# A change to a kernel

A Trainium2 kernel in raw Bass. Each change is traced through the code before it is run; then its result is given, and at the end why.

## The inputs

The reference program's inputs, by name, type and shape:

~~~text
x: float32 [4, 1024, 512]
cond_2048: float32 [4, 1024]
cond_1024: float32 [4, 512]
L0_cond_norm1_g: float32 [512]
L0_cond_norm1_b: float32 [512]
L0_cond_norm2_g: float32 [512]
L0_cond_norm2_b: float32 [512]
L0_cond_Wx: float32 [1024, 512]
L0_cond_bx: float32 [1024]
L0_cond_Wz: float32 [1024, 512]
L0_cond_bz: float32 [1024]
L0_cond_Wf: float32 [512, 1024]
L0_cond_bf: float32 [512]
L0_cond_Wada: float32 [1536, 1024]
L0_cond_bada: float32 [1536]
L0_cond_Wc1: float32 [1024, 1024]
L0_cond_bc1: float32 [1024]
L0_cond_Wc2: float32 [1024, 1024]
L0_cond_bc2: float32 [1024]
L0_cond_Wdbc1: float32 [96, 1024]
L0_cond_Wdt1: float32 [1024, 64]
L0_cond_bdt1: float32 [1024]
L0_cond_Alog1: float32 [1024, 16]
L0_cond_Dp1: float32 [1024]
L0_cond_Wdbc2: float32 [96, 1024]
L0_cond_Wdt2: float32 [1024, 64]
L0_cond_bdt2: float32 [1024]
L0_cond_Alog2: float32 [1024, 16]
L0_cond_Dp2: float32 [1024]
~~~

## The kernel

This version passes the check below. Parts that the changes do not touch are left out, as marked.

~~~python
import math
import concourse.bass as bass
from concourse import mybir
from contextlib import ExitStack
fp32 = mybir.dt.float32
ALU = mybir.AluOpType
ACT = mybir.ActivationFunctionType
B, S, D, E, N, R = 4, 1024, 512, 1024, 16, 64
P = 128
TC = 512
NC = B * S // TC
DT = D // P
ET = E // P
KE = E // P
TB = TC // P
RD = R + 2 * N
LOW = -40.0
EPS = 1e-5
PA, PBZ, PZD, PDP, PBX, NP_ = 0, N, N + 1, N + 2, N + 3, N + 4
NU = 2 * B * ET
def setup_kernel(nc, t, scratch):
    with ExitStack() as ctx:
        def sb(name, shape):
            return ctx.enter_context(nc.sbuf_tensor(name, shape, fp32))
        def sem(name):
            return ctx.enter_context(nc.semaphore(name))
        ident, par = t["ident"], t["par_sb"]
        xn2 = sb("xn2", [P, NC * TB, D])
        wada = xn2[:, 0:24, :].rearrange("p a d -> p (a d)").rearrange("p (k m) -> p k m", k=KE)
# ... lines 30 to 53 left out
        ps = [ctx.enter_context(nc.psum_tensor(f"ps{i}", [P, TC], fp32)) for i in range(8)]
# ... lines 55 to 81 left out
        def fold_bank(f, h):
            return ps[(0, 4)[h] if f % 2 == 0 else (1, 2)[h]]
        def xn_tile(c, d):
            return xn2[:, TB * c:TB * (c + 1), d * P:(d + 1) * P]
        NF = 2 * ET
        FA = 2
        NORM_AT = (5, 6, 8, 9, 10, 12, 13, 14)
        TURN_AT = (6, 7, 9, 10, 11, 13, 14, 15)
        FP = ET + 1
        @block.sync
        def _(sp):
            sp.dma_start(ct[:], t["cT"]).then_inc(c_in, 16)
            sp.dma_start(bz[:, :, 0], t["bz"]).then_inc(bz_in, 16)
            def load_small():
                for n, src, m in ((0, "g1", 0), (1, "b1", 0), (2, "bada", 0), (3, "bada", 1), (6, "bada", 2)):
                    sp.dma_start(rows[:, n, :], t[src][m * D:(m + 1) * D].partition_broadcast(B)).then_inc(rows_in, 16)
                sp.dma_start(wdbc[:], t["wdbcT"]).then_inc(fold_in, 16)
                sp.dma_start(par[:], t["par"]).then_inc(fold_in, 16)
                for n, name in enumerate(("g2", "b2")):
                    sp.dma_start(cols[:, n, :], t[name]).then_inc(cols_in, 16)
                sp.dma_start(bfb[:], t["bf"].partition_broadcast(P)).then_inc(cols_in, 16)
            def gain_round_trip():
                sp.wait_ge(row_step, 5)
                sp.dma_start(scratch["gs"], rows[:, 4:6, :]).then_inc(gs_out, 16)
                sp.wait_ge(gs_out, 16)
                sp.dma_start(gs[:].rearrange("p b m d -> p (b m d)"),
                             scratch["gs"].rearrange("b m d -> (b m d)").partition_broadcast(P)).then_inc(gs_in, 16)
            def store_tokens(c):
                sp.wait_ge(xnt_ready, DT * (c + 1))
                for d in range(DT):
                    sp.dma_start(scratch["xn"][c, :, d, :].rearrange("p (j t) -> p j t", j=TB),
                                 xn_tile(c, d)).then_inc(xnt_first[c] if c < 2 else xnt_out, 16)
            def store_folded(g):
                sp.wait_ge(wczt_ready, g + 1)
                sp.dma_start(scratch["wz"][g], wczt[:, g % 2, :]).then_inc(wcz_out[g % 2], 16)
            def store_projection(d, c):
                sp.wait_ge(dbo_ready[d], c + 1)
                sp.dma_start(scratch["dl"][d, c], dbo[0:R, d, :]).then_inc(dbo_out[d], 16)
                sp.dma_start(scratch["bc"][d, c // 2, :, c % 2 * TC:(c % 2 + 1) * TC],
                             dbo[R:RD, d, :]).then_inc(dbo_out[d], 16)
            def load_first_units():
                sp.wait_ge(wcz_out[0], 16)
                sp.dma_start(wz0[:], scratch["wz"][0]).then_inc(wz0_in, 16)
                for k in range(2):
                    sp.dma_start(wdt[:, k, :], t["wdtT"][k]).then_inc(wdt_in[k], 16)
            def load_first_products():
                sp.wait_ge(dbo_out[0], 64)
                sp.wait_ge(ones_ready, 1)
                for h in range(2):
                    sp.dma_start(dl[0:R, h * TC:(h + 1) * TC], scratch["dl"][0, h]).then_inc(dl_in, 16)
                sp.dma_start(dl[R:R + N, :], scratch["bc"][0, 0, 0:N, :]).then_inc(dl_in, 16)
                for i in range(BR):
                    sp.dma_start(bst[:, i, :], scratch["bc"][0, 0, POOLED[i], :].partition_broadcast(P)).then_inc(b_in[i], 16)
            for f in range(NF):
# ... lines 136 to 140 left out
                if f in (1, 2):
                    half = slice((f - 1) * KE // 2, f * KE // 2)
                    sp.dma_start(wada[:, half, :], t["wadaT"][:, half, :]).then_inc(wada_in, 16)
                if f == FA + 1:
                    gain_round_trip()
# ... lines 146 to 174 left out
        def _(pool):
# ... lines 176 to 189 left out
            for c in range(NC):
                k = c % 2
                for half in range(2):
                    pool.wait_ge(ve_ready, 2 * c + half + 1)
                    if half == 1 and c > 0:
                        pool.wait_ge(n2_ready, TB * c)
                    nc.gpsimd.tensor_tensor(rs[:, half, :], ve[:], mhalf[:], ALU.pow).then_inc(rs_ready, 1)
                pool.wait_ge(x1_ready, TB * c + TB)
                if c > 0:
# ... lines 199 to 209 left out
        def _(act):
            for j in range(2):
                half = slice(j * KE // 2, (j + 1) * KE // 2)
                act.dma_start(wz[:, half, 0:D], t["Wz"][:, half, :]).then_inc(wz_in[j], 16)
            nc.scalar.preload_act_table_set("natural_log_exp_and_others")
            act.wait_ge(bz_in, 16)
            nc.scalar.activation(wz[:, :, D:D + 1], bz[:], ACT.Copy).then_inc(bz_ready, 1)
            act.wait_ge(cc_step, 1)
            nc.scalar.activation(cc[:], cc[:], ACT.Exp, scale=-1.0).then_inc(cc_step, 1)
            act.wait_ge(cc_step, 2)
            nc.scalar.activation(cc[:], cc[:], ACT.Ln, bias=1.0).then_inc(cc_step, 1)
            act.wait_ge(cc_step, 3)
            nc.scalar.activation(cc[:], cc[:], ACT.Exp, scale=-1.0).then_inc(cc_step, 1)
            act.wait_ge(fold_in, 32)
            nc.scalar.activation(par[:, :, :, PA:PA + N].rearrange("p a e n -> p (a e) n"),
                                 par[:, :, :, PA:PA + N].rearrange("p a e n -> p (a e) n"),
                                 ACT.Exp).then_inc(par_ready, 1)
            act.wait_ge(cols_in, 48)
            def transposed_tokens(c):
                for d in range(DT):
                    act.wait_ge(xnt_mm, DT * c + d + 1)
                    nc.scalar.activation(xn_tile(c, d), ps[7][:].rearrange("p (j t) -> p j t", j=TB), ACT.Identity,
                                         scale=cols[:, 0, d:d + 1], bias=cols[:, 1, d:d + 1]).then_inc(xnt_ready, 1)
            def normalised(c):
                act.wait_ge(off_ready, c + 1)
                if c == 0:
                    act.wait_ge(ada_mm, 3)
                for j in range(TB):
                    nc.scalar.activation(xn2[:, TB * c + j, :], xin[:, c % 2, j, :], ACT.Identity, scale=rs[:, 1, j:j + 1],
                                         bias=off[:, j:j + 1]).then_inc(n2_ready, 1)
            for f in range(NF + 1):
# ... lines 241 to 244 left out
                if f < NF:
# ... lines 246 to 251 left out
                    if f == 0:
                        act.wait_ge(fold_in, 32)
                    bcz = par[:, f // ET, f % ET, PBZ:PBZ + 1]
                    nc.scalar.activation(bcz, fold_bank(f, 1)[:, TC // 2:TC // 2 + 1], ACT.Identity,
                                         bias=bcz).then_inc(bcz_ready, 1)
                if f >= 1:
# ... lines 258 to 267 left out
                if FP <= f < FP + 2:
                    c = f - FP
                    act.wait_ge(dbc_mm[0], c + 1)
                    if c >= 1:
                        act.wait_ge(dbo_out[0], 32 * c)
                    nc.scalar.activation(dbo[:, 0, :], ps[5][0:RD, :], ACT.Identity,
                                         bias=dbias[:, 0:1]).then_inc(dbo_ready[0], 1)
        @block.vector
        def _(dve):
# ... lines 277 to 280 left out
            dve.wait_ge(par_ready, 1)
            nc.vector.tensor_scalar(par[:, :, :, PA:PA + N].rearrange("p a e n -> p (a e) n"),
                                    par[:, :, :, PA:PA + N].rearrange("p a e n -> p (a e) n"),
                                    -1.0, None, ALU.mult).then_inc(par_ready, 1)
            dve.wait_ge(ada_mm, 2)
# ... lines 286 to 299 left out
            def normalise(c):
                b, k = c // 2, c % 2
                for half in range(2):
                    for j in range(TB):
                        if half == 0 and j == 0:
                            dve.wait_ge(x_in[k], 16 * (b + 1))
                        if half == 1:
                            dve.wait_ge(x1_ready, TB * c + j + 1)
                        nc.vector.bn_stats(st[:, j, :], xin[:, k, j, :]).then_inc(stats_step, 1)
                    dve.wait_ge(stats_step, 16 * c + 8 * half + TB)
                    nc.vector.memset(pad[:], 0.0)
                    for j in range(TB):
                        nc.vector.bn_aggr(mv[:, j, :], st[:, j, :]).then_inc(stats_step, 1)
                    dve.wait_ge(stats_step, 16 * c + 8 * half + 8)
                    if c > 0 or half > 0:
                        dve.wait_ge(rs_ready, 2 * c + half)
                    nc.vector.tensor_scalar(ve[:], mv[:, :, 1], EPS, None, ALU.add).then_inc(ve_ready, 1)
                    if half == 0:
                        for j in range(TB):
                            nc.vector.scalar_tensor_tensor(out=xin[:, k, j, :], in0=xin[:, k, j, :], scalar=mv[:, j, 0:1],
# ... lines 320 to 337 left out
            dve.wait_ge(bcz_ready, NF)
            nc.vector.tensor_scalar(par[:, 0, :, PBX], par[:, 0, :, PBX], -LOW, None, ALU.add).then_inc(par_ready, 1)
            nc.vector.tensor_tensor(par[:, :, :, PZD], par[:, :, :, PBZ], par[:, :, :, PDP],
                                    ALU.mult).then_inc(par_ready, 1)
            for c in range(2):
# ... lines 343 to 348 left out
        def _(pe):
# ... lines 350 to 362 left out
            def transposed(f):
# ... lines 364 to 377 left out
                last = nc.tensor.matmul(ps[5 + d][0:RD, DT * RD:DT * RD + 1], wdbc[:, d, e, :],
                                        par[:, d, e, PBZ:PBZ + 1], start=False, stop=(e == ET - 1),
                                        skip_group_check=True)
                last.then_inc(wczt_mm, 1)
            def transpose_tokens(c, d):
                pe.wait_ge(n2_ready, TB * (c + 1))
                if c + d > 0:
                    pe.wait_ge(xnt_ready, DT * c + d)
                for j in range(TB):
                    last = nc.tensor.matmul(ps[7][:, j * P:(j + 1) * P], xn2[:, TB * c + j, d * P:(d + 1) * P],
                                            ident[:], start=True, stop=True, is_transpose=True)
                last.then_inc(xnt_mm, 1)
            def project(d, c, bank):
                for k in range(DT):
                    last = nc.tensor.matmul(bank[0:RD, :], wproj[:, d, k, :], xn_tile(c, k),
                                            start=(k == 0), stop=(k == DT - 1))
                last.then_inc(dbc_mm[d], 1)
# ... lines 395 to 436 left out
KINDS = "EVAVEVAPAVAPAPAV"
SCALE_STEPS = {0: ((2, 0), (2, 1)), 3: ((6, 0),), 5: ((6, 1),), 6: ((8, 0),), 7: ((8, 1),), 8: ((10, 0),),
               9: ((10, 1),), 10: ((12, 0),), 11: ((12, 1),), 12: ((14, 0),), 13: ((14, 1),)}
SPREAD = [n for n in range(N) if KINDS[n] == "E"]
SEQ = ET * N
HR = 5
LAG = 4
DR = 2
BR = 4
KD = R + N + 1
def kind(q):
    return KINDS[q % N]
def before(kinds, q):
    return sum(KINDS.count(x) * (q // N) + KINDS[:q % N].count(x) for x in kinds)
POOLED = [q for q in range(NU * N) if kind(q) in "VP"]
TURNED = [q for q in range(NU * N) if kind(q) in "AE"]
SCALED = [q for q in range(NU * N) if kind(q) == "A"]
def inflow_step(i):
    return max(POOLED[i - DR] + 1, POOLED[i] // N * N - 2)
INFLOWS_AT = {q: [i for i in range(DR, len(POOLED)) if inflow_step(i) == q] for q in range(NU * N)}
def ssm_kernel(nc, t, scratch):
    with ExitStack() as ctx:
        def sb(name, shape):
            return ctx.enter_context(nc.sbuf_tensor(name, shape, fp32))
        def sem(name):
            return ctx.enter_context(nc.semaphore(name))
        ident, par = t["ident"], t["par_sb"]
        cres = sb("cres", [P, N, S])
        bst, dl, xn, wz, wdt = (t[n] for n in ("bst", "dl", "xn0", "wzs", "wdt"))
        hbuf = sb("hbuf", [P, HR, S])
        delta, du = (sb(n, [P, 2, S]) for n in ("delta", "du"))
        soft, ud, yrd, silu, ybuf, dec, dut = (sb(n, [P, S]) for n in (
            "soft", "ud", "yrd", "silu", "ybuf", "dec", "dut"))
        abuf = sb("abuf", [P, 2, S])
        bt = sb("bt", [P, 2, ET, N])
# ... lines 472 to 476 left out
        y = ctx.enter_context(nc.psum_tensor("y", [P, S], fp32))
        slot = [ctx.enter_context(nc.psum_tensor(f"slot{i}", [P, S], fp32)) for i in range(2)]
        mbw = ctx.enter_context(nc.psum_tensor("mb", [P, S], fp32))
# ... lines 480 to 488 left out
        turned, bt_mm, dut_mm, scaled, bt_ready, dut_ready = (sem(n) for n in (
            "turned", "bt_mm", "dut_mm", "scaled", "bt_ready", "dut_ready"))
        dps_mm, z_mm, mx_mm, ytr_mm, ud_mm, summed, proj_mm = (sem(n) for n in (
            "dps_mm", "z_mm", "mx_mm", "ytr_mm", "ud_mm", "summed", "proj_mm"))
        soft_step, soft_ready, ud_ready, decay_ready, y_read, sig_step, sig_ready = (sem(n) for n in (
            "soft_step", "soft_ready", "ud_ready", "decay_ready", "y_read", "sig_step", "sig_ready"))
        delta_ready, du_ready, scanned, dve_prod, silu_ready, gated, proj_read = (sem(n) for n in (
            "delta_ready", "du_ready", "scanned", "dve_prod", "silu_ready", "gated", "proj_read"))
# ... lines 497 to 506 left out
        TAIL = (B - 1) * ET
        def backward(k):
            return k // ET % 2 == 1
        def wtile(k):
            return k % (2 * ET)
        def pair(k):
            return k // (2 * ET) * ET + k % ET
        def half(h):
            return slice(h * TC, (h + 1) * TC)
        def gates(k):
            return k > 0 and backward(k - 1)
        def has_mx(k):
            return not gates(k) and k % (2 * ET) != 0
        def mx_index(k):
            return k // (2 * ET) * ET + (ET - 1 if backward(k) else k % ET - 1)
        def z_step(k):
            return 9 if gates(k) else 7
        def projection_of(k):
            return (k // (2 * ET) - 1) * ET + k % ET if gates(k) and k >= 2 * ET else None
        def dbc_job(k):
            return k - ET - 1 if ET < k < ET + 1 + NC - 2 else None
        def z_tile(k):
            return mbw[:] if k > 0 else y[:]
        def z_bank(k, h):
            return z_tile(k)[:, half(h)]
        def wait_scanned_out(eng, q):
            if kind(q) == "V":
                eng.wait_ge(dve_prod, before("V", q + 1))
            else:
                eng.wait_ge(scanned, q + 1)
        def wait_product(eng, q):
            if kind(q) == "V":
                eng.wait_ge(dve_prod, before("V", q + 1))
            else:
                eng.wait_ge(pool_prod, before("PAE", q + 1))
        def yp_tile(i):
            return (ybuf if i < TAIL - 1 else soft)[:].rearrange("p (e t) -> p e t", e=ET)
        def gated_tile(e):
            if e < DT:
                return xn[:, e // 2, e % 2 * 2:e % 2 * 2 + 2, :].rearrange("p a t -> p (a t)")
            return (delta[:, 0, :], du[:, 0, :], ud[:], ybuf[:])[e - DT]
        def skip_tile(i):
            if i == TAIL - 1:
                return wz[:]
            return skip[:] if i < TAIL else cres[:, i - TAIL, 0:D]
        def x_tile(i):
            if i == TAIL - 1:
                return wx[:]
            return xres[:] if i < TAIL else cres[:, i - TAIL, D:2 * D]
        def tail_bank(i):
            j = i - TAIL
            if j in (2, 3):
                return slot[1][:, half(j - 2)]
            if j in (4, 5):
                return y[:, half(j - 4)]
            return mb[j % 2]
        def wait_loaded(eng, i):
            if i == TAIL - 1:
                eng.wait_ge(last_in, 48)
            else:
                eng.wait_ge(yp_in, 48 * (i + 1))
        @block.sync
        def _(sp):
            def load_wz(k):
                sp.dma_start(wz[:], scratch["wz"][wtile(k)]).then_inc(wz_in, 16)
            def load_wdt(k):
                sp.dma_start(wdt[:, k % 2, :], t["wdtT"][wtile(k)]).then_inc(wdt_in[k % 2], 16)
            def load_dl(g):
                if g >= 2:
                    sp.wait_ge(dbc_out, 128 * (g // 2))
                for h in range(2):
                    sp.dma_start(dl[0:R, half(h)], scratch["dl"][g % 2, g // 2 * 2 + h]).then_inc(dl_in, 16)
                sp.dma_start(dl[R:R + N, :], scratch["bc"][g % 2, g // 2, 0:N, :]).then_inc(dl_in, 16)
            def load_tokens(b, h):
                sp.dma_start(xn[:, h], scratch["xn"][2 * b + h]).then_inc(xn_in[h], 16)
            def load_b(i):
                q = POOLED[i]
                g = q // SEQ
                sp.dma_start(bst[:, i % BR, :],
                             scratch["bc"][g % 2, g // 2, q % N, :].partition_broadcast(P)).then_inc(b_in[i % BR], 16)
            def load_c(g, n):
                sp.dma_start(cres[:, n, :],
                             scratch["bc"][g % 2, g // 2, N + n, :].partition_broadcast(P)).then_inc(c_in[n], 16)
            def load_forward_y(k):
                if k < NU - 1 and projection_of(k) is not None:
                    sp.wait_ge(proj_mm, projection_of(k) + 1)
                elif 2 * ET <= k < NU - 1:
                    sp.wait_ge(proj_mm, projection_of(k - ET) + 1)
                if pair(k) > 0:
                    sp.wait_ge(yg_out, 16 * pair(k))
                sp.wait_ge(y_out, 16 * (pair(k) + 1))
                sp.dma_start(ybuf[:], scratch["yf"][pair(k)]).then_inc(yf_in, 16)
            def load_outcome(i, landed):
                sp.dma_start(skip_tile(i), scratch["xs"][i // TB, :, i % TB, :]).then_inc(landed, 16)
                sp.dma_start(x_tile(i), t["xT"][i]).then_inc(landed, 16)
            def load_gated(i, landed):
                sp.dma_start(yp_tile(i), scratch["yg"][i // ET].rearrange("e p t -> p e t")[
                    :, :, i % ET * P:(i % ET + 1) * P]).then_inc(landed, 16)
            def store_gated(k):
                sp.wait_ge(gated, pair(k) + 1)
                sp.dma_start(scratch["yg"][k // (2 * ET), k % ET], ybuf[:]).then_inc(yg_out, 16)
            def store_result(i):
                sp.wait_ge(proj_read, i + 1)
                sp.dma_start(t["out"][i], x_tile(i)).then_inc(out_out, 16)
            def load_last_gated(e):
                k = NU - ET + e
                sp.wait_ge(yg_out, 16 * (pair(k) + 1))
                sp.dma_start(gated_tile(e), scratch["yg"][B - 1, e]).then_inc(early_in if e < ET - 2 else tile6_in, 16)
            def store_dbc(j):
                c = j + 2
                for d in range(2):
                    sp.wait_ge(dbc_ready, 2 * j + d + 1)
                    sp.dma_start(scratch["dl"][d, c], dbc[0:R, d, :]).then_inc(dbc_out, 16)
                    sp.dma_start(scratch["bc"][d, c // 2, :, c % 2 * TC:(c % 2 + 1) * TC],
                                 dbc[R:RD, d, :]).then_inc(dbc_out, 16)
            for n in range(3):
                load_c(0, n)
            for k in range(NU):
# ... lines 625 to 627 left out
                for c in range(N):
# ... lines 629 to 646 left out
                    if c == 0 and k + 1 < NU:
                        sp.wait_ge(z_mm, 2 * k + 2)
                        load_wz(k + 1)
                        if k + 2 < NU:
                            load_wdt(k + 2)
                    if c == 0 and backward(k) and e == ET - 1 and k + 1 < NU:
                        for h in range(2):
                            sp.wait_ge(z_mm, 2 * k + h + 1)
                            load_tokens(b + 1, h)
                    if c == 3 and gates(k):
                        load_forward_y(k - 1)
                    if k == NU - 1 and c == 0:
                        sp.wait_ge(z_mm, 2 * k + 2)
                        sp.wait_ge(mx_mm, 2 * B * ET)
                        load_outcome(block_now, last_in)
# ... lines 662 to 698 left out
                            sp.wait_ge(out_out, 16 * block_now)
                        load_outcome(block_now, yp_in)
                    if c == 13 and block_now is not None and k < NU - 1:
                        sp.wait_ge(yg_out, 16 * (pair(k - 1) + 1))
                        load_gated(block_now, yp_in)
                    if e == ET - 1 and k + 1 < NU and c >= 5:
                        wait_product(sp, q - 5)
                        load_c(k // ET + 1, c - 5)
                    if e == 0 and k >= ET and c < 5:
                        wait_product(sp, q - 5)
                        load_c(k // ET, N - 5 + c)
            for i in range(TAIL, B * ET):
                store_result(i)
            sp.wait_ge(out_out, 16 * B * ET)
            sp.wait_ge(y_out, 16 * B * ET)
            sp.wait_ge(yg_out, 16 * (B * ET - 1))
            sp.wait_ge(si_out, 16 * B * (ET - 1))
        @block.tensor
        def _(pe):
            def delta_product(k):
                pe.wait_ge(wdt_in[k % 2], 16 * (k // 2 + 1))
                pe.wait_ge(dl_in, 48 * (k // ET + 1))
                for h in range(2):
                    if k >= 2 and has_mx(k - 2):
                        pe.wait_ge(silu_ready, mx_index(k - 2) + 1)
                    elif k >= 2 and dbc_job(k - 2) is not None:
                        pe.wait_ge(dbc_ready, 2 * dbc_job(k - 2) + h + 1)
                    elif k >= 2 and h == 0 and projection_of(k - 2) is not None:
                        pe.wait_ge(proj_read, projection_of(k - 2) + 1)
                    elif k >= 1:
                        pe.wait_ge(dut_ready, 2 * k - 1 + h)
                    nc.tensor.matmul(mb[h], wdt[:, k % 2, :], dl[:, half(h)], start=True, stop=True).then_inc(dps_mm, 1)
            def z_part(k, h, ks):
                if 0 in ks:
                    pe.wait_ge(xn_in[h], 16 * (k // (2 * ET) + 1))
                    pe.wait_ge(wz_in, 16 * (k + 1))
                    if k > 0 and gates(k - 1):
                        pe.wait_ge(gated, pair(k - 2) + 1)
                    elif k > 0:
                        pe.wait_ge(delta_ready, k + 1)
                    if h == 0 and k > 0 and k % ET == 0:
                        pe.wait_ge(bt_ready, k // ET + 1)
                for i in ks:
                    last = nc.tensor.matmul(z_bank(k, h), wz[:, i * P:(i + 1) * P], xn[:, h, i, :],
                                            start=(i == 0), stop=(i == DT - 1))
                if DT - 1 in ks:
                    last.then_inc(z_mm, 1)
            def mx_part(k, h, ks):
                if 0 in ks:
                    pe.wait_ge(wx_in, 16 * (mx_index(k) + 1))
                    pe.wait_ge(dut_ready, 2 * (k + 1) + h + 1)
                for i in ks:
                    last = nc.tensor.matmul(mb[h], wx[:, i * P:(i + 1) * P], xn[:, h, i, :],
                                            start=(i == 0), stop=(i == DT - 1))
                if DT - 1 in ks:
                    last.then_inc(mx_mm, 1)
            def skip_terms(k):
                pe.wait_ge(ud_ready, k + 1)
                if k > 0:
                    pe.wait_ge(y_read, k)
                else:
                    pe.wait_ge(du_ready, 1)
                for j in range(ET):
                    last = nc.tensor.matmul(y[:, j * P:(j + 1) * P], ud[:, j * P:(j + 1) * P], ident[:],
                                            start=(j % TB == 0), stop=False, is_transpose=True, skip_group_check=True)
                last.then_inc(ud_mm, 1)
            def sum_chunk(q):
                wait_product(pe, q)
                for j in range(ET):
                    last = nc.tensor.matmul(y[:, j * P:(j + 1) * P], hbuf[:, q % HR, j * P:(j + 1) * P], ident[:],
                                            start=False, stop=(q % N == N - 1), is_transpose=True,
                                            skip_group_check=True)
                last.then_inc(summed, 1)
            def turn_inflow(q):
                a = before("A", q)
                pe.wait_ge(scaled, 2 * (a + 1))
                wait_scanned_out(pe, q - 2)
                for j in range(ET):
                    last = nc.tensor.matmul(slot[q % 2][:, j * P:(j + 1) * P], abuf[:, a % 2, j * P:(j + 1) * P],
                                            ident[:], start=True, stop=True, is_transpose=True)
                last.then_inc(turned, 1)
            def spread_inflow(q):
                pe.wait_ge(dut_ready, 2 * (q // N) + 2)
                i = SPREAD.index(q % N)
                pe.wait_ge(diag_ready[i], q // SEQ + 1)
                if q >= 2:
                    wait_scanned_out(pe, q - 2)
                for j in range(ET):
                    last = nc.tensor.matmul(slot[q % 2][:, j * P:(j + 1) * P], dut[:, j * P:(j + 1) * P], diag[:, i, j, :],
                                            start=True, stop=True)
                last.then_inc(turned, 1)
            def turn_b(g):
                bank = mb[0] if g > 0 else slot[1]
                if g > 0 and gates(ET * g - 1):
                    pe.wait_ge(gated, pair(ET * g - 2) + 1)
                elif g > 0:
                    pe.wait_ge(delta_ready, ET * g + 1)
                pe.wait_ge(dl_in, 48 * (g + 1))
                for j in range(ET):
                    last = nc.tensor.matmul(bank[:, j * N:(j + 1) * N], dl[R:R + N, j * P:(j + 1) * P],
                                            ident[R:R + N, R:R + N], start=True, stop=True, is_transpose=True)
                last.then_inc(bt_mm, 1)
            def turn_du(k, h):
                pe.wait_ge(du_ready, k + 1)
                for j in range(TB):
                    last = nc.tensor.matmul(mb[h][:, j * P:(j + 1) * P],
                                            du[:, k % 2, (TB * h + j) * P:(TB * h + j + 1) * P], ident[:],
                                            start=True, stop=True, is_transpose=True)
                last.then_inc(dut_mm, 1)
            def transpose_y(k):
                pe.wait_ge(y_read, k + 1)
                pe.wait_ge(yf_in, 16 * (pair(k) + 1))
                for h in range(2):
                    if k + 2 < NU:
                        pe.wait_ge(delta_ready, k + 3)
                    elif k == NU - 2 and h == 0:
                        pe.wait_ge(proj_read, projection_of(k) + 1)
                    elif k == NU - 2:
                        pe.wait_ge(proj_read, projection_of(k + 1) + 1)
                    else:
                        pe.wait_ge(scanned, NU * N - 1)
                    bank = mb[h] if k < NU - 1 else slot[0][:, half(h)]
                    for j in range(TB):
                        nc.tensor.matmul(bank[:, j * P:(j + 1) * P], yrd[:, (TB * h + j) * P:(TB * h + j + 1) * P],
                                         ident[:], start=(j == 0), stop=False, is_transpose=True, skip_group_check=True)
                    for j in range(TB):
                        last = nc.tensor.matmul(bank[:, j * P:(j + 1) * P], ybuf[:, (TB * h + j) * P:(TB * h + j + 1) * P],
                                                ident[:], start=False, stop=(j == TB - 1), is_transpose=True,
                                                skip_group_check=True)
                    last.then_inc(ytr_mm, 1)
            def make_dbc(j, d):
                if d == 0:
                    pe.wait_ge(xc_in, 16 * (j + 1))
                    pe.wait_ge(pj_in, 32)
                for i in range(DT):
                    last = nc.tensor.matmul(mb[d][0:RD, :], wproj[:, d, i, :], xc[:, i, :],
                                            start=(i == 0), stop=(i == DT - 1))
                last.then_inc(dbc_mm, 1)
            def project_tile(bank, e, tokens):
                for m in range(DT):
                    nc.tensor.matmul(bank[:, m * P:(m + 1) * P], wf[:, e, m * P:(m + 1) * P], tokens,
                                     start=(e == 0 and m == 0), stop=False, skip_group_check=True)
            def add_skip(i, bank):
                for m in range(DT):
                    last = nc.tensor.matmul(bank[:, m * P:(m + 1) * P], skip_tile(i)[:, m * P:(m + 1) * P], ident[:],
                                            start=False, stop=True, is_transpose=True, skip_group_check=True)
                last.then_inc(proj_mm, 1)
            def project(i, bank, es):
                if 0 in es:
                    wait_loaded(pe, i)
                    pe.wait_ge(wf_in, 16)
                for e in es:
                    project_tile(bank, e, yp_tile(i)[:, e, :])
                if ET - 1 in es:
                    add_skip(i, bank)
            def project_last(i, es):
                j = i - TAIL
                if 0 in es:
                    pe.wait_ge(early_in, 16 * (ET - 2))
                    if j < 2:
                        pe.wait_ge(gated, pair(NU - 2) + 1)
                    elif j < 4:
# ... lines 861 to 882 left out
            for k in range(NU):
                e, zs = k % ET, z_step(k)
                new_b = (k + 1) % ET == 0
                for c in range(N):
# ... lines 887 to 900 left out
                        pe.wait_ge(dut_ready, 2 * k + 2)
                        make_dbc(dbc_job(k - 1), 1)
                    if c == 0 and k > 0 and projection_of(k - 1) is not None:
                        project(projection_of(k - 1), mb[0], range(ET // 2, ET))
                    if c == 7 and gates(k):
                        transpose_y(k - 1)
                    if k + 1 < NU:
                        if c == zs - 1 and new_b:
                            turn_b((k + 1) // ET)
                        if zs <= c < zs + 4:
                            z_part(k + 1, (c - zs) // 2, range((c - zs) % 2 * 2, (c - zs) % 2 * 2 + 2))
                        if c == zs + 5:
                            turn_du(k + 1, 0)
                        if c == zs + 6:
                            turn_du(k + 1, 1)
                    if has_mx(k) and c >= 13:
                        mx_part(k, (c - 13) // 2, range((c - 13) % 2 * 2, (c - 13) % 2 * 2 + 2))
                    if c == 15 and dbc_job(k) is not None:
                        pe.wait_ge(dut_ready, 2 * (k + 1) + 1)
                        make_dbc(dbc_job(k), 0)
                    if c == 15 and projection_of(k) is not None and k + 1 < NU:
                        pe.wait_ge(dut_ready, 2 * (k + 1) + 1)
                        project(projection_of(k), mb[0], range(0, ET // 2))
                    if k == NU - 1 and c == 1:
                        pe.wait_ge(dut_ready, 2 * NU)
                    if k == NU - 1 and 1 <= c <= 4:
                        project(projection_of(k), mb[1], range(2 * (c - 1), 2 * c))
                    if k == NU - 1 and 9 <= c <= 14:
                        for i in range(TAIL, TAIL + 2):
                            project_last(i, (c - 9,))
                    if k == NU - 1 and c == 15:
                        for i in range(TAIL, TAIL + 2):
                            project_last(i, (ET - 2,))
            for q in range(NU * N - LAG, NU * N):
                sum_chunk(q)
            project_last(TAIL + 2, range(ET - 1))
            transpose_y(NU - 1)
            project_last(TAIL + 3, range(ET - 1))
            for i in range(TAIL, TAIL + 4):
                project_last(i, (ET - 1,))
            for i in range(TAIL + 4, B * ET):
                project_last(i, range(ET))
        @block.scalar
        def _(act):
            nc.scalar.preload_act_table_set("natural_log_exp_and_others")
            def softplus_start(k):
                if k > 0:
                    act.wait_ge(delta_ready, k)
                if k >= 2 and has_mx(k - 2):
                    act.wait_ge(silu_ready, mx_index(k - 2) + 1)
                act.wait_ge(dps_mm, 2 * k + 2)
                nc.scalar.activation(soft[:], mbw[:], ACT.Abs).then_inc(soft_step, 1)
                act.wait_ge(soft_step, 2 * k + 1)
                nc.scalar.activation(soft[:], soft[:], ACT.Exp, scale=-1.0).then_inc(soft_step, 1)
            def softplus_end(k):
                act.wait_ge(soft_step, 2 * k + 2)
                nc.scalar.activation(soft[:], soft[:], ACT.Ln, bias=1.0).then_inc(soft_ready, 1)
            def skip_term(k):
                f = wtile(k)
                act.wait_ge(z_mm, 2 * k + 2)
                if k > 0:
                    act.wait_ge(ud_mm, k)
                nc.scalar.activation(ud[:], z_tile(k), ACT.Identity, scale=par[:, f // ET, f % ET, PDP:PDP + 1],
                                     bias=par[:, f // ET, f % ET, PZD:PZD + 1]).then_inc(ud_ready, 1)
            def sigmoid_half(k, h):
                i = 2 * mx_index(k) + h
                act.wait_ge(mx_mm, i + 1)
                nc.scalar.activation(soft[:, half(h)], mb[h], ACT.Relu,
                                     bias=par[:, 0, k % ET, PBX:PBX + 1]).then_inc(sig_step, 1)
                act.wait_ge(sig_step, 3 * i + 1)
                nc.scalar.activation(soft[:, half(h)], soft[:, half(h)], ACT.Exp, scale=-1.0).then_inc(sig_step, 1)
                act.wait_ge(sig_step, 3 * i + 2)
                nc.scalar.activation(soft[:, half(h)], soft[:, half(h)], ACT.Ln, scale=math.exp(-LOW),
                                     bias=1.0).then_inc(sig_step, 1)
                act.wait_ge(sig_step, 3 * i + 3)
                nc.scalar.activation(soft[:, half(h)], soft[:, half(h)], ACT.Exp, scale=-1.0).then_inc(sig_ready, 1)
            def copy_y(k):
                act.wait_ge(summed, N * (k + 1))
                if k > 0 and backward(k - 1):
                    act.wait_ge(ytr_mm, 2 * pair(k - 1) + 2)
                elif k > 0:
                    act.wait_ge(y_out, 16 * (pair(k - 1) + 1))
                nc.scalar.activation(yrd[:], y[:], ACT.Copy).then_inc(y_read, 1)
            def scale_half(q, h):
                a, g, n = before("A", q), q // SEQ, q % N
                act.wait_ge(dut_ready, 2 * (q // N) + h + 1)
                act.wait_ge(bt_ready, g + 1)
                if a >= 2:
                    act.wait_ge(turned, before("AE", SCALED[a - 2] + 1))
                for j in range(TB * h, TB * h + TB):
                    last = nc.scalar.activation(abuf[:, a % 2, j * P:(j + 1) * P], dut[:, j * P:(j + 1) * P],
                                                ACT.Copy, scale=bt[:, g % 2, j, n:n + 1])
                last.then_inc(scaled, 1)
            def copy_bt(g):
                act.wait_ge(bt_mm, g + 1)
                bank = mb[0] if g > 0 else slot[1]
                nc.scalar.activation(bt[:, g % 2].rearrange("p e n -> p (e n)"), bank[:, 0:ET * N],
                                     ACT.Copy).then_inc(bt_ready, 1)
            def make_diagonal(g, i):
                n = SPREAD[i]
                act.wait_ge(bt_ready, g + 1)
                if g > 0:
                    act.wait_ge(turned, before("AE", (g * ET - 1) * N + n + 1))
                for j in range(ET):
                    last = nc.scalar.activation(diag[:, i, j, :], ident[:], ACT.Copy, scale=bt[:, g % 2, j, n:n + 1])
                last.then_inc(diag_ready[i], 1)
            def copy_dut(k, h):
                act.wait_ge(dut_mm, 2 * k + h + 1)
                if k > 0:
                    act.wait_ge(turned, before("AE", (k - 1) * N + SPREAD[-1] + 1))
                if k > 0:
                    act.wait_ge(scaled, 2 * KINDS.count("A") * k - 1 + h)
                nc.scalar.activation(dut[:, half(h)], mb[h], ACT.Copy).then_inc(dut_ready, 1)
            def evict_dbc(j, d):
                act.wait_ge(dbc_mm, 2 * j + d + 1)
                if j > 0:
                    act.wait_ge(dbc_out, 64 * j)
                nc.scalar.activation(dbc[:, d, :], mb[d][0:RD, :], ACT.Identity,
                                     bias=dbias[:, d:d + 1]).then_inc(dbc_ready, 1)
            softplus_start(0)
            softplus_end(0)
            copy_bt(0)
            make_diagonal(0, 0)
            skip_term(0)
            for h in range(2):
                copy_dut(0, h)
            make_diagonal(0, 1)
            for k in range(NU):
                f, zs = wtile(k), z_step(k)
                new_b = (k + 1) % ET == 0
                for c in range(N):
                    q = N * k + c
                    if c == 0:
                        act.wait_ge(delta_ready, k + 1)
                    if kind(q) in "AE":
                        if before("AE", q) > 0:
                            act.wait_ge(scanned, TURNED[before("AE", q) - 1] + 1)
                        decays = dec[:]
                    else:
                        if q >= 2:
                            wait_scanned_out(act, q - 2)
                        elif q == 1:
                            act.wait_ge(bt_ready, 1)
                        decays = slot[q % 2][:]
                    nc.scalar.activation(decays, delta[:, k % 2, :], ACT.Exp,
                                         scale=par[:, f // ET, f % ET, PA + c:PA + c + 1]).then_inc(decay_ready, 1)
                    if c == LAG and k > 0:
                        copy_y(k - 1)
                    if c == 1 and k > 0 and k % ET == 0:
                        make_diagonal(k // ET, 1)
                    if c in SCALE_STEPS:
                        for n, h in SCALE_STEPS[c]:
                            scale_half(N * k + n, h)
                    if c == 1 and k > 0 and has_mx(k - 1):
                        sigmoid_half(k - 1, 1)
                    if c in (0, 1) and k > 0 and dbc_job(k - 1) is not None:
                        evict_dbc(dbc_job(k - 1), c)
                    if k + 1 < NU:
                        if c == 4:
                            softplus_start(k + 1)
                        if c == 5:
                            softplus_end(k + 1)
                        if c == zs - 1 and new_b:
                            copy_bt((k + 1) // ET)
                        if c == zs + 4:
                            skip_term(k + 1)
                        if c == 14 and new_b:
                            make_diagonal((k + 1) // ET, 0)
                        if c == zs + 5:
                            copy_dut(k + 1, 0)
                        if c == min(zs + 7, N - 1):
                            copy_dut(k + 1, 1)
                    if c == 15 and has_mx(k):
                        sigmoid_half(k, 0)
            copy_y(NU - 1)
        @block.gpsimd
        def _(pool):
            def inflow(i):
                q = POOLED[i]
                k = q // N
                pool.wait_ge(b_in[i % BR], 16 * (i // BR + 1))
                pool.wait_ge(du_ready, k + 1)
                nc.gpsimd.tensor_tensor(bst[:, i % BR, :], bst[:, i % BR, :], du[:, k % 2, :], ALU.mult).then_inc(pool_b, 1)
            def product(q):
                pool.wait_ge(c_in[q % N], 16 * (q // SEQ + 1))
                pool.wait_ge(scanned, q + 1)
                nc.gpsimd.tensor_tensor(hbuf[:, q % HR, :], hbuf[:, q % HR, :], cres[:, q % N, :],
                                        ALU.mult).then_inc(pool_prod, 1)
            for i in range(DR):
                inflow(i)
            for k in range(NU):
                for c in range(N):
                    q = N * k + c
                    if q >= 1 and kind(q - 1) != "V":
                        product(q - 1)
                    for i in INFLOWS_AT[q]:
                        inflow(i)
            if kind(N - 1) != "V":
                product(NU * N - 1)
        @block.vector
        def _(dve):
            def finish_delta(k):
                dve.wait_ge(soft_ready, k + 1)
                if k >= 2:
                    dve.wait_ge(decay_ready, N * (k - 1))
                nc.vector.scalar_tensor_tensor(out=delta[:, k % 2, :], in0=mbw[:], scalar=0.0, in1=soft[:],
                                               op0=ALU.max, op1=ALU.add).then_inc(delta_ready, 1)
            def inflow_factor(k):
                f = wtile(k)
                dve.wait_ge(ud_ready, k + 1)
                dve.wait_ge(delta_ready, k + 1)
                if k >= 2:
                    dve.wait_ge(pool_b, before("VP", N * (k - 1)))
                    dve.wait_ge(dut_mm, 2 * (k - 1))
                nc.vector.scalar_tensor_tensor(out=du[:, k % 2, :], in0=z_tile(k),
                                               scalar=par[:, f // ET, f % ET, PBZ:PBZ + 1],
                                               in1=delta[:, k % 2, :], op0=ALU.add, op1=ALU.mult).then_inc(du_ready, 1)
            def make_silu(k):
                dve.wait_ge(sig_ready, 2 * mx_index(k) + 2)
                stored = k // (2 * ET) * (ET - 1) + (ET - 1 if backward(k) else k % ET - 1)
                if stored > 0:
                    dve.wait_ge(si_out, 16 * stored)
                nc.vector.scalar_tensor_tensor(out=silu[:], in0=mbw[:], scalar=par[:, 1, k % ET, PBX:PBX + 1],
                                               in1=soft[:], op0=ALU.add, op1=ALU.mult).then_inc(silu_ready, 1)
            def gate_y(k):
                b, e = k // (2 * ET), k % ET
                if e > 0:
                    dve.wait_ge(si_in, 16 * ((ET - 1) * b + e))
                else:
                    dve.wait_ge(silu_ready, mx_index(k) + 1)
                bank = mbw if k < NU - 1 else slot[0]
                dve.wait_ge(ytr_mm, 2 * pair(k) + 2)
                nc.vector.tensor_tensor(ybuf[:], bank[:], silu[:], ALU.mult).then_inc(gated, 1)
            def finish_result(i, bank):
                for m in range(DT):
                    last = nc.vector.scalar_tensor_tensor(
                        out=x_tile(i)[:, m * P:(m + 1) * P], in0=bank[:, m * P:(m + 1) * P],
                        scalar=gate[:, m, i // ET:i // ET + 1], in1=x_tile(i)[:, m * P:(m + 1) * P],
                        op0=ALU.mult, op1=ALU.add)
                last.then_inc(proj_read, 1)
            def read_projection(i, bank):
                dve.wait_ge(proj_mm, i + 1)
                wait_loaded(dve, i)
                finish_result(i, bank)
            finish_delta(0)
            inflow_factor(0)
            for k in range(NU):
                zs = z_step(k)
                step = -1 if backward(k) else 1
                for c in range(N):
                    q = N * k + c
                    dve.wait_ge(decay_ready, q + 1)
                    if kind(q) in "AE":
                        dve.wait_ge(turned, before("AE", q + 1))
                        decays, inflows = dec, slot[q % 2]
                    else:
                        dve.wait_ge(pool_b, before("VP", q + 1))
                        decays, inflows = slot[q % 2], bst[:, before("VP", q) % BR, :]
                    if q >= HR:
                        dve.wait_ge(summed, q - HR + 1)
                    h = slot[q % 2] if kind(q) == "V" else hbuf[:, q % HR, :]
                    nc.vector.tensor_tensor_scan(h[:, ::step], decays[:, ::step], inflows[:, ::step], 0.0,
                                                 ALU.mult, ALU.add).then_inc(scanned, 1)
                    if kind(q) == "V":
                        dve.wait_ge(scanned, q + 1)
                        dve.wait_ge(c_in[c], 16 * (q // SEQ + 1))
                        nc.vector.tensor_tensor(hbuf[:, q % HR, :], slot[q % 2][:], cres[:, c, :],
# ... lines 1168 to 1177 left out
                    if c == 7 and gates(k):
                        gate_y(k - 1)
                    if c == zs + 4 and k + 1 < NU:
                        inflow_factor(k + 1)
            gate_y(NU - 1)
# ... lines 1183 to 1186 left out
def build(nc, t):
    with ExitStack() as ctx:
        scratch = {
            "gs": nc.dram_tensor("gs_s", (B, 2, D), fp32).ap(),
            "wz": nc.dram_tensor("wz_s", (2 * ET, P, D), fp32).ap(),
            "xn": nc.dram_tensor("xn_s", (NC, P, DT, TC), fp32).ap(),
            "dl": nc.dram_tensor("dl_s", (2, NC, R, TC), fp32).ap(),
            "bc": nc.dram_tensor("bc_s", (2, B, 2 * N, S), fp32).ap(),
            "xs": nc.dram_tensor("xs_s", (NC, P, TB, D), fp32).ap(),
            "yf": nc.dram_tensor("yf_s", (B * ET, P, S), fp32).ap(),
            "si": nc.dram_tensor("si_s", (B * ET, P, S), fp32).ap(),
            "yg": nc.dram_tensor("yg_s", (B, ET, P, S), fp32).ap(),
            "wproj": nc.dram_tensor("wproj_s", (P, 2 * DT * RD), fp32).ap(),
            "dbias": nc.dram_tensor("dbias_s", (RD, 2), fp32).ap(),
        }
        t["ident"] = ctx.enter_context(nc.sbuf_tensor("ident", [P, P], fp32))
        t["par_sb"] = ctx.enter_context(nc.sbuf_tensor("par", [P, 2, ET, NP_], fp32))
        for name, shape in (("xn0", [P, 2, DT, TC]), ("bst", [P, BR, S]), ("dl", [KD, S]),
                            ("wzs", [P, D]), ("wdt", [KD, 2, P]), ("gate_sb", [P, DT, B])):
            t[name] = ctx.enter_context(nc.sbuf_tensor(name, shape, fp32))
        for name in ("dl_in", "ones_ready", "wzs_in"):
            t[name] = ctx.enter_context(nc.semaphore(name))
        for name, count in (("b_in", BR), ("wdt_in", 2), ("xn_in", 2)):
            t[name] = [ctx.enter_context(nc.semaphore(f"{name}{i}")) for i in range(count)]
        setup_kernel(nc, t, scratch)
        ssm_kernel(nc, t, scratch)
def kernel(**inputs):
# ... lines 1214 to 1217 left out
    def tiles(m):
        return m.reshape(m.shape[0] // P, P, *m.shape[1:]).swapaxes(0, 1)
    x = a["x"]
    xc = x.reshape(NC, TB, P, D).transpose(0, 2, 1, 3)
    par = np.concatenate([np.concatenate([
        tiles(a[f"Alog{d}"]),
        *(tiles(a[n].reshape(E, 1)) for n in (f"bc{d}", f"bc{d}", f"Dp{d}", "bx"))], axis=2)[:, None]
        for d in (1, 2)], axis=1)
    arrays = {
# ... lines 1227 to 1240 left out
        "wfT": a["Wf"].T.reshape(ET, P, D),
        "par": par,
    }
    nc = bacc.Bacc("TRN2", target_bir_lowering=False, num_devices=1)
    feed, t = {}, {}
    for name, v in arrays.items():
        v = np.ascontiguousarray(v)
        feed[f"in_{name}"] = v
        t[name] = nc.dram_tensor(f"in_{name}", v.shape, mybir.dt.from_np(v.dtype), kind="ExternalInput").ap()
    t["out"] = nc.dram_tensor("out_t", (B * ET, P, D), fp32, kind="ExternalOutput").ap()
# ... lines 1251 to 1255 left out
~~~

## The check

Each version is built for the chip and then run in the instruction-level simulator with its race detector on. The run must end, and the outputs must be finite and agree with the reference within bounds. A version can fail by a data race, a semaphore race, a deadlock, NaN or inf, wrong values, a read of memory that it has not written, or a refusal by the build. The simulator fills memory that was never written with NaN and refuses most reads of bytes that still belong to an earlier tile.

## Change 1, to the kernel above

~~~diff
--- before.py
+++ after.py
@@ -753,7 +753,7 @@
                 if DT - 1 in ks:
                     last.then_inc(mx_mm, 1)
             def skip_terms(k):
-                pe.wait_ge(ud_ready, k + 1)
+                pe.wait_ge(ud_ready, 2 * k + 2)
                 if k > 0:
                     pe.wait_ge(y_read, k)
                 else:
@@ -955,12 +955,12 @@
             def softplus_end(k):
                 act.wait_ge(soft_step, 2 * k + 2)
                 nc.scalar.activation(soft[:], soft[:], ACT.Ln, bias=1.0).then_inc(soft_ready, 1)
-            def skip_term(k):
+            def skip_half(k, h):
                 f = wtile(k)
-                act.wait_ge(z_mm, 2 * k + 2)
+                act.wait_ge(z_mm, 2 * k + h + 1)
                 if k > 0:
                     act.wait_ge(ud_mm, k)
-                nc.scalar.activation(ud[:], z_tile(k), ACT.Identity, scale=par[:, f // ET, f % ET, PDP:PDP + 1],
+                nc.scalar.activation(ud[:, half(h)], z_bank(k, h), ACT.Identity, scale=par[:, f // ET, f % ET, PDP:PDP + 1],
                                      bias=par[:, f // ET, f % ET, PZD:PZD + 1]).then_inc(ud_ready, 1)
             def sigmoid_half(k, h):
                 i = 2 * mx_index(k) + h
@@ -1021,7 +1021,8 @@
             softplus_end(0)
             copy_bt(0)
             make_diagonal(0, 0)
-            skip_term(0)
+            for h in range(2):
+                skip_half(0, h)
             for h in range(2):
                 copy_dut(0, h)
             make_diagonal(0, 1)
@@ -1060,10 +1061,10 @@
                             softplus_start(k + 1)
                         if c == 5:
                             softplus_end(k + 1)
+                        if c in (zs + 2, zs + 4):
+                            skip_half(k + 1, (c - zs - 2) // 2)
                         if c == zs - 1 and new_b:
                             copy_bt((k + 1) // ET)
-                        if c == zs + 4:
-                            skip_term(k + 1)
                         if c == 14 and new_b:
                             make_diagonal((k + 1) // ET, 0)
                         if c == zs + 5:
@@ -1107,7 +1108,7 @@
                                                op0=ALU.max, op1=ALU.add).then_inc(delta_ready, 1)
             def inflow_factor(k):
                 f = wtile(k)
-                dve.wait_ge(ud_ready, k + 1)
+                dve.wait_ge(ud_ready, 2 * k + 2)
                 dve.wait_ge(delta_ready, k + 1)
                 if k >= 2:
                     dve.wait_ge(pool_b, before("VP", N * (k - 1)))
~~~

### Trace

1. The diff, hunk by hunk.
   - `skip_terms`: the PE wait on `ud_ready` goes from `k + 1` to `2 * k + 2`.
   - `skip_term(k)` becomes `skip_half(k, h)`. It waits `z_mm >= 2 * k + h + 1`, reads `z_bank(k, h)`, and writes `ud[:, half(h)]`. Each half increments `ud_ready` once.
   - Prologue: two halves for k = 0, before `copy_dut(0, h)`.
   - Scalar loop: half 0 of tile k+1 at `c == zs + 2` and half 1 at `zs + 4`. The full call at `zs + 4` goes.
   - `inflow_factor`: the DVE wait on `ud_ready` goes from `k + 1` to `2 * k + 2`.

2. Counts. Each tile gives `ud_ready` two increments. After the prologue the value is 2, after step k = 0 it is 4, and after step 62 (tile 63) it is 128. `skip_terms(0)` waits 2, `skip_terms(31)` waits 64 and `skip_terms(63)` waits 128; `inflow_factor` uses the same numbers. Both increments come from ScalarE, which the Trainium skill (ScalarE/VectorE queues, in the PSUM page) calls strict FIFO, and the awaited value needs both increments in any case. No other printed line waits on `ud_ready`.

3. Does `z_mm >= 2 * k + h + 1` really mean half h? In `z_part`, `if DT - 1 in ks: last.then_inc(z_mm, 1)` fires once per half. For k+1 the loop `zs <= c < zs + 4` gives half 0 parts at zs and zs+1, then half 1 parts at zs+2 and zs+3. For tile 1 (zs = 7), half 0 ends at c = 8 with `z_mm` = 3 and half 1 ends at c = 10 with 4. `skip_half(1, 0)` waits 3 and `skip_half(1, 1)` waits 4. For tile 63, `gates(62)` is true, so zs = 9 and the waits are 127 and 128. The SP waits `z_mm, 2 * k + h + 1` before `load_tokens` use the same numbering. The tile 0 z products are in omitted lines; the helper's increment numbering still holds if halves run in order, as the `load_tokens` waits assume for every batch.

4. Bank conflict: ScalarE now reads half 0 while PE may be writing half 1. `half(h)` spans 512 fp32, which is 2048 bytes, one bank. The three kinds of wide tensor here (`y`, two `slot`, `mbw`) are four tensors of 4096 bytes each, filling all 16 KiB, so each half is a whole bank. For k > 0, the read is mbw columns 0:512 and the write is columns 512:1024. For k = 0 the same split holds in `y`. The Trainium skill (PSUM page) says that different banks can be accessed together; the conflict is per bank and quadrant. The new overlap is legal.

5. Can anything else write `z_bank(k+1, 0)` between zs+2 and zs+4? `turn_b` writes `mb[0]` at zs-1, before the z product, and half 0 waits `bt_ready` for it. `turn_du(k + 1, 0)` comes at zs+5 and waits `du_ready, k + 1` in its own numbering, after DVE has read both banks. `mx_part` starts at c = 13 and waits `dut_ready`. The printed mbw writers at c = 15 also wait for `dut_ready`. Nothing enters the window.

6. ScalarE and DVE both read the z bank. `inflow_factor(k)` reads all of `z_tile(k)`, and its wait at `2 * k + 2` requires both ScalarE halves to be complete. With the old constant this wait would have opened too early; the changed constant closes it.

7. Overwriting `ud` two steps earlier: could PE still be reading the previous tile? Each half waits `ud_mm, k`, and `last.then_inc(ud_mm, 1)` is on the last of eight transposes of `skip_terms(k-1)`. For tile 1 the wait is 1, for tile 32 it is 32, and for tile 63 it is 63. The Trainium skill (TensorE page) has matmuls completing in program order, so the last one covers all eight. The guard is present on both halves.

8. Does that wait now come too early in the queue and stall for ever? The `skip_terms(k)` call is in omitted lines. It starts the accumulation in `y` with `start=(j % TB == 0)`, so it must precede the first `sum_chunk` of tile k. The epilogue sums the last LAG = 4 chunks, so chunk 16k is summed about c = 4. It needs `y_read, k`, given by `copy_y(k - 1)` at ScalarE c = 4. The new half 0 sits at c = 9 or 11, after that in the ScalarE queue. No cycle arises.

9. Deadlock through the z product: ScalarE at c = zs+2 now waits for PE up to c = zs+1. What may PE need first from ScalarE?
   - zs = 7: ScalarE stands at c = 9, having issued decays through 9 and, since the `SCALE_STEPS` block stands above, (10, 0) and (10, 1). PE through c = 8 would have to turn an A chunk of index 12 to be stuck. The old call at ScalarE c = 11 waited for PE c = 10 with only chunks through 12 scaled, so a PE lookahead of 4, reaching chunk 14, would already have hung. The lookahead is therefore at most 3, and at c = 8 it reaches 11, whose highest A is 10.
   - zs = 9: ScalarE stands at c = 11 with (12, 1) issued. PE through c = 10 reaches at most 13, highest A 12. The scan that `turn_inflow(12)` requires is chunk 10, whose decay is issued.
   - `z_part` also needs `delta_ready, k + 1` or `gated`. The softplus work for tile k+1 is at c = 4 and 5, and `gate_y(k - 1)` is at DVE c = 7. `transpose_y` needs `y_read` from c = 4. All precede the new wait.

10. Loads on SP: at k = 15, `load_tokens(1, h)` and `load_wz(16)` are issued at c = 0 and wait on `z_mm` of tile 15, which is already old. Tile 16's half 0 is not held by anything behind the new `skip_half`.

11. Could `ud_ready` pass a waiting DVE by a whole tile? The increment for tile k+1 needs its z product. That needs `delta_ready` for tile k+1, or the gate of step k, and both are issued by DVE after `inflow_factor(k)`. PE's `skip_terms(k)` comes before `ud_mm` reaches k+1. Each wait is met only by its own pair.

12. Operands: `ud[:, half(h)]` and the PSUM half are both [128, 512] fp32, and the scale and bias are the same [P, 1] slices. PZD for both directions is written in setup before this block. The two halves write all 1024 columns before the transposes. The end-of-kernel reuse of `ud` by `gated_tile(6)` is guarded in omitted lines, but the last writer of `ud` stays at k = 62, c = 13.

13. Weighing: no step leaves a fault. The riskiest new access is the early ScalarE read of bank 0 and overwrite of `ud[:, 0:512]` while PE works on half 1. It is closed by `act.wait_ge(z_mm, 2 * k + h + 1)` with `act.wait_ge(ud_mm, k)`, and on the consumer side by `2 * k + 2`. The forecast is a pass; what remains is a possible use of `ud_ready` in an omitted line.

Verdict before the run: it passes the check (chance of passing: 93 in 100).

### Result

The version passed the check. It also gave the right result on a Trainium2 chip.

## Why change 1 passed

A near version failed with a data race:

~~~text
PsumBankConflict: PSUM bank conflict (core 0): DVE READ(y) and the earlier Activation READ(y) both use PSUM bank 0, partitions 0-31, and nothing orders them: the earlier instruction is Activation instruction #152 and engine DVE is only synchronized with Activation instructions through #142.
Prior Instruction I-23562 : ACT Activation wait:S[z_mm]>=2 out=[dt.float32@ud_set:[[1024, 128], [1, 1024]]] in=[dt.float32@y_set:[[1024, 128], [1, 1024]], dt.float32@par_set+17:[[320, 128], [1, 1]], dt.float32@par_set+18:[[320, 128], [1, 1]], 0] func=ActivationFunctionType.Identity  update:S[ud_ready]++1
[cut]
~~~

From that version to this one (the hunks that bear on the fault; 4 others are left out):

~~~diff
--- before.py
+++ after.py
@@ -957,10 +956,10 @@
                 act.wait_ge(soft_step, 2 * k + 2)
                 nc.scalar.activation(soft[:], soft[:], ACT.Ln, bias=1.0).then_inc(soft_ready, 1)
-            def skip_term(k):
+            def skip_half(k, h):
                 f = wtile(k)
-                act.wait_ge(z_mm, 2 * k + 2)
+                act.wait_ge(z_mm, 2 * k + h + 1)
                 if k > 0:
                     act.wait_ge(ud_mm, k)
-                nc.scalar.activation(ud[:], z_tile(k), ACT.Identity, scale=par[:, f // ET, f % ET, PDP:PDP + 1],
+                nc.scalar.activation(ud[:, half(h)], z_bank(k, h), ACT.Identity, scale=par[:, f // ET, f % ET, PDP:PDP + 1],
                                      bias=par[:, f // ET, f % ET, PZD:PZD + 1]).then_inc(ud_ready, 1)
             def sigmoid_half(k, h):
@@ -1109,5 +1109,5 @@
             def inflow_factor(k):
                 f = wtile(k)
-                dve.wait_ge(z_mm, 2 * k + 2)
+                dve.wait_ge(ud_ready, 2 * k + 2)
                 dve.wait_ge(delta_ready, k + 1)
                 if k >= 2:
~~~

After the change, ScalarE and VectorE still both read the z tile. ScalarE does so in `skip_half`, and VectorE in `inflow_factor` through `in0=z_tile(k)`. The rule, stated by the Trainium skill's PSUM page and by the message, is that two engines may not use one bank and quadrant unordered, even for two reads.

The line that keeps them apart is `dve.wait_ge(ud_ready, 2 * k + 2)`. Each tile now gives `ud_ready` two increments, so that value means both ScalarE halves are complete.

The near version waited there on `z_mm, 2 * k + 2`, which says only that PE has finished. Its message names the ScalarE read with `wait:S[z_mm]>=2`, output `ud` and input `y`, so it is tile 0. The DVE side is likely `inflow_factor(0)`. Its other wait, `delta_ready`, leads back through `finish_delta(0)` to `softplus_end(0)`. Between that activation and the skip term stand one `copy_bt` and eight diagonal activations. That fits "only synchronized with Activation instructions through #142" against #152.

The halves themselves are safe. Each is 512 fp32, one whole bank, so ScalarE reads one bank while PE writes the other, and each read waits for `z_mm, 2 * k + h + 1`.

The trace in hindsight. The forecast was right. Step 6 decided it: VectorE reads the whole z tile, and its wait needs both halves. Steps 3 and 4 close the new overlap with PE.



Steps 8, 9 and 11 rest partly on left-out lines: the calls of `skip_terms`, `turn_inflow` and, inside the loops, `finish_delta` are not printed. Step 9 bounds the PE lookahead by arguing from the kernel before the change. Step 12 leaves the late reuse of `ud` to left-out guards. The pass settles these doubts for the simulator, and the right result on the chip agrees. Step 13 ranked the early bank 0 read as riskiest, whereas the near version broke at the pair of step 6.

To carry over. When one engine's PSUM read is split into halves, check that every other engine reading the same banks is ordered with each half it shares a bank with, as here by a wait for the count of the last half, because the producer's semaphore does not order two readers.
